# A change to a kernel

A Trainium2 kernel in raw Bass. Each change is traced through the code before it is run; then its result is given, and at the end why.

## The inputs

From the reference program:

~~~python
kernel_name = 'mk_audio_tower_d2_tok_audfeat512_r4_db443b'
~~~

The reference program's inputs, by name, type and shape:

~~~text
x: float32 [8, 4096, 128]
L0_tok_W: float32 [1, 128]
L0_tok_b: float32 [1]
L0_attn_ln_w: float32 [128]
L0_attn_Wc: float32 [128, 64]
L0_attn_Wqkv: float32 [64, 384]
L0_attn_Wreso: float32 [64, 16]
L0_attn_qn_w: float32 [32]
L0_attn_kn_w: float32 [32]
L0_attn_Wg: float32 [64, 128]
L0_attn_head_decay: float32 [4]
L0_attn_temperature: float32 [1]
L0_attn_Wp: float32 [128, 128]
L0_attn_mem_w: float32 [128]
L0_ffn_Wr: float32 [128, 8]
L0_ffn_br: float32 [8]
L0_ffn_W1: float32 [8, 128, 512]
L0_ffn_b1: float32 [8, 512]
L0_ffn_W2: float32 [8, 512, 128]
L0_ffn_b2: float32 [8, 128]
L1_attn_video_embeds: float32 [128, 64, 128]
L1_attn_Wq: float32 [128, 128]
L1_attn_bq: float32 [128]
L1_attn_Wk: float32 [128, 128]
L1_attn_bk: float32 [128]
L1_attn_Wv: float32 [128, 128]
L1_attn_bv: float32 [128]
L1_attn_Wo: float32 [128, 128]
L1_attn_bo: float32 [128]
L1_ffn_router_w: float32 [128, 8]
L1_ffn_w1: float32 [8, 128, 512]
L1_ffn_b1: float32 [8, 512]
L1_ffn_w2: float32 [8, 512, 128]
L1_ffn_b2: float32 [8, 128]
L1_ffn_gamma: float32 [8, 128]
L1_ffn_beta: float32 [8, 128]
~~~

## The kernel

This version passes the check below. Parts that the changes do not touch are left out, as marked.

~~~python
from contextlib import ExitStack
import numpy as np
import concourse.bass as bass
from concourse import mybir
F32 = mybir.dt.float32
F32R = mybir.dt.float32r
BF16 = mybir.dt.bfloat16
I32 = mybir.dt.int32
U32 = mybir.dt.uint32
ALU = mybir.AluOpType
ACT = mybir.ActivationFunctionType
X = mybir.AxisListType.X
ds = bass.ds
P = 128
B, S, D = 8, 4096, 128
BLOCK, TOP = 128, 16
L = S // BLOCK * TOP
N = B * L
G = N // P
# ... lines 20 to 23 left out
E, F = 8, 512
FC = F // P
# ... lines 26 to 30 left out
SUB = KC // P
SPARE = E * P
ROW = {1: D, 2: D + 2}
SLOT_TILES = {1: G + E, 2: 2 * G + E}
LN_EPS, RMS_EPS = 1e-5, 1e-6
# ... lines 36 to 39 left out
    block = np.zeros((P, H0, V1))
# ... lines 41 to 72 left out
class Steps:
    def __init__(self, engine, semaphore):
        self.engine, self.semaphore, self.base, self.k = engine, semaphore, 0, 0
    def mark(self, instruction):
        instruction.then_inc(self.semaphore, 1)
        self.k += 1
    def wait(self):
        self.engine.wait_ge(self.semaphore, self.base + self.k)
    def wait_apart(self, mark):
        self.wait()
        self.engine.memset(mark, 0.0)
    def then(self, instruction):
        self.mark(instruction)
        self.wait()
    def turn(self, i, per):
        self.outer, self.per = self.base + self.k, per
        self.base, self.k = self.outer + i * per, 0
    def end(self, turns):
        assert self.k == self.per, (self.k, self.per)
        self.base, self.k = self.outer + turns * self.per, 0
class Kept:
    def __init__(self, nc, ctx, has):
        def sb(n, s, d=F32):
            return ctx.enter_context(nc.sbuf_tensor(n, s, d))
# ... lines 97 to 103 left out
        self.result_dram = {k: nc.dram_tensor(f"result{k}", [SPARE + k * N, D], F32).ap() for k in SLOT_TILES}
    def until_attention(self, nc, ctx):
        def sb(n, s, d=F32):
            return ctx.enter_context(nc.sbuf_tensor(n, s, d))
        self.keys = sb("keys", [P, H1 * KEYS], F32R)
        self.values = sb("values", [P, H1, KEYS // P, DH1])
# ... lines 110 to 113 left out
        self.rows = sb("rows", [P, 2, TOP], U32)
# ... lines 115 to 135 left out
        def _(pool):
            pool.sem_clear(range(first.num, last.num + 1))
class LayerNorm:
    def __init__(self, nc, ctx, phase, scale=1.0, eps=LN_EPS):
        sb, _, sem = allocators(nc, ctx, phase)
        self.scale, self.eps = scale, eps
        self.stats, self.mv = sb("stats", [P, G, 6]), sb("mv", [P, G, 2])
        self.square, self.root = sb("square", [P, G]), sb("root", [P, G])
        self.steps, self.square_ready, self.root_ready = sem("norm_steps"), sem("square_ready"), sem("root_ready")
    def roots(self, pool, K, before=None):
# ... lines 146 to 151 left out
    def batch_root(self, pool, K, b):
        part = slice(b * TB, (b + 1) * TB)
        pool.wait_ge(self.square_ready, b + 1)
        inverse_root(pool, K, self.root[:, part], self.square[:, part]).then_inc(self.root_ready, 1)
    def batches(self, dve, hidden, rows, ready, ring=B, used=None, after=None, before=None):
        for b in range(B + 1):
# ... lines 158 to 162 left out
            if b > 0:
# ... lines 164 to 166 left out
                for g in range((b - 1) * TB, b * TB):
                    ins = dve.tensor_scalar(rows[:, g % (ring * TB), 0:D], hidden[:, g, :], self.mv[:, g, 0:1], self.root[:, g:g + 1],
                                            ALU.subtract, ALU.mult)
                ins.then_inc(ready, 1)
            if b < B:
# ... lines 172 to 175 left out
                part = slice(b * TB, (b + 1) * TB)
# ... lines 177 to 182 left out
def select_and_project(nc, a, K):
    with ExitStack() as ctx:
        sb, ps, sem = allocators(nc, ctx, "select")
# ... lines 186 to 207 left out
        consts_in, weights_in = sem("consts_in"), sem("weights_in")
# ... lines 209 to 216 left out
        weights_landed = 16 * (7 + 2 * H1 + 1 + 2)
        x_chunks = a["x"].rearrange("b (k t) d -> (b k) (t d)", t=BLOCK).rearrange("(f p) n -> f p n", p=P)
        emb_rows = a["L1_attn_video_embeds"].rearrange("v f d -> (v f) d").rearrange("(t p) d -> p t d", p=P)
        ident = K.const("ident")
# ... lines 221 to 255 left out
            def _(pool):
                pool.wait_ge(consts_in, 48)
                for c in range(1, CHUNKS, 2):
                    pool.wait_ge(x_in[c % 4], (c // 4 + 1) * 16)
                    pool.wait_ge(chunks_reduced, c + 1)
                    pool.tensor_tensor(prod[:, 1], xbuf[:, c % 4], wtok[:, None, :].to_broadcast(per_token), ALU.mult).then_inc(odd_products, 1)
                    if c > HALF:
                        if c == HALF + 1:
                            pool.wait_ge(rows_back, 16)
                        for g in range((c - HALF - 1) * 2, (c - HALF + 1) * 2):
                            gather_rows(pool, a, K, g, K.gathered)
# ... lines 267 to 377 left out
def retention(nc, a, K):
    with ExitStack() as ctx:
        sb, _, sem = allocators(nc, ctx, "retention")
        qk = sb("qk", [P, G, 2 * D])
        params = sb("params", [P, G, H0, 4])
        square = sb("square", [P, B * TB * 2 * H0])
# ... lines 384 to 399 left out
        rows_in = [sem(f"values_gates_in{i}") for i in range(2)]
# ... lines 401 to 408 left out
        ident = K.const("ident")
        with ExitStack() as inner:
# ... lines 411 to 416 left out
            RING = 2
            rows = sb1("rows", [P, RING * TB, D])
# ... lines 419 to 427 left out
            with nc.Block() as block:
                @block.sync
                def _(sp):
                    sp.dma_start(K.rows_dram.rearrange("(f p r) -> f p r", p=P, r=TOP)[1], K.rows[:, 1]).then_inc(rows_out, 16)
                    sp.wait_ge(rows_out, 16)
                    sp.dma_start(K.rowidx[:, G // 2:G], K.rows_dram.rearrange("(g p) -> p g", p=P)[:, G // 2:G],
                                 allow_slow_non_contiguous=True).then_inc(rows_back, 16)
                    for b in range(B):
                        sp.wait_ge(vg_kept, TB * (b + 1))
                        sp.dma_start(rows_dram[b], vg[:, b % 2].rearrange("p i d -> p (i d)")).then_inc(spilled[b % 2], 16)
                    for s in range(2):
                        sp.wait_ge(spilled[s], 16 * (B // 2))
                @block.gpsimd
                def _(pool):
                    for b in range(B):
                        norm.batch_root(pool, K, b)
                        if 1 <= b <= B // 2:
                            if b == 1:
                                pool.wait_ge(rows_back, 16)
                            late = b + B // 2 - 1
                            for g in range(late * TB, (late + 1) * TB):
                                gather_rows(pool, a, K, g, K.gathered_late[b - 1])
                @block.vector
                def _(dve):
# ... lines 452 to 482 left out
                        steps.then(dve.tensor_tensor(cld[:, 0].rearrange("p (i h) -> p i h", i=TB), K.const("steps")[:, :, None].to_broadcast([P, TB, H0]),
                                                     rate[:, 0:1, :].to_broadcast([P, TB, H0]), ALU.mult))
# ... lines 485 to 492 left out
                    def square_sums(b):
                        dve.wait_ge(qk_copied, 2 * (b + 1))
                        part = qk[:, b * TB:(b + 1) * TB, :].rearrange("p i d -> p (i d)")
# ... lines 496 to 518 left out
                def _(act):
                    def turned(b):
                        act.wait_ge(xnT_ready, b + 1)
                        if b > 0:
                            act.wait_ge(latent_ready, b)
                        act.activation(xnT[:], psT[:, b % 2, :], ACT.Copy).then_inc(xnT_copied, 1)
# ... lines 525 to 560 left out
                def _(pe):
                    pe.wait_ge(weights_ready, 4)
                    def turn_rows(b):
                        pe.wait_ge(xn_ready, b + 1)
                        if b > 1:
                            pe.wait_ge(xnT_copied, b - 1)
                        for i in range(TB):
                            mm = pe.transpose(psT[:, b % 2, i * P:(i + 1) * P], rows[:, (b % RING) * TB + i, :], ident)
                        mm.then_inc(xnT_ready, 1)
# ... lines 570 to 600 left out
        with ExitStack() as inner:
# ... lines 602 to 604 left out
            values = sb2("values", [P, 2, TB, H0, V1])
            swap = sb2("swap", [P, TB * 2 * D])
            turn = sb2("turn", [P, TB * 2 * D])
# ... lines 608 to 614 left out
            ms, root = sb2("ms", [P, 2, 2]), sb2("root", [P, 2, 2])
# ... lines 616 to 625 left out
            with nc.Block() as block:
                @block.sync
                def _(sp):
                    for b in range(B):
                        if b > 1:
                            sp.wait_ge(gr_ready, 2 * (b - 1))
                            sp.wait_ge(values_ready, b - 1)
                        sp.dma_start(vg[:, b % 2].rearrange("p i d -> p (i d)"), rows_dram[b]).then_inc(rows_in[b % 2], 16)
                @block.gpsimd
                def _(pool):
# ... lines 636 to 655 left out
                    def add_rows(p):
                        pool.wait_ge(y_read, p + 1)
                        rows = K.hidden[:, tile_of(p, 0):tile_of(p, 2), :]
# ... lines 659 to 701 left out
                def _(dve):
# ... lines 703 to 721 left out
                    def rotate(b):
# ... lines 723 to 726 left out
                        dve.tensor_tensor(turn[:], turn[:], swap[:], ALU.add).then_inc(added, 1)
                        dve.wait_ge(added, b + 1)
                        by_head = turn[:].rearrange("p (g d) -> p g d", d=DH0)
                        dve.tensor_tensor(by_head, by_head, square[:, b * CHUNK:(b + 1) * CHUNK, None].to_broadcast([P, CHUNK, DH0]), ALU.mult).then_inc(rotated, 1)
                    def finish_features(b):
                        s = b % 2
                        dve.wait_ge(rows_in[s], 16 * (b // 2 + 1))
# ... lines 734 to 738 left out
                        dve.scalar_tensor_tensor(rows_of(b), turn[:], 0.0, low[:], ALU.max, ALU.add).then_inc(features_ready, 1)
# ... lines 740 to 768 left out
                    def finish(p):
                        dve.wait_ge(y_ready, p + 1)
                        dve.wait_ge(gr_ready, p + 1)
                        dve.tensor_tensor(gr[:, p % 2].rearrange("p t d -> p (t d)"), psO[:, 1], gr[:, p % 2].rearrange("p t d -> p (t d)"), ALU.mult).then_inc(y_read, 1)
# ... lines 773 to 866 left out
        clear_semaphores(nc, rows_out, norm.root_ready)
def route_and_mix(nc, a, K, top, out=None):
    last = top == 2
    if last:
        names = {"router": "L1_ffn_router_w", "w1": "L1_ffn_w1", "b1": "L1_ffn_b1", "w2": "L1_ffn_w2", "b2": "L1_ffn_b2"}
    else:
        names = {"router": "L0_ffn_Wr", "w1": "L0_ffn_W1", "b1": "L0_ffn_b1", "w2": "L0_ffn_W2", "b2": "L0_ffn_b2"}
    tiles = SLOT_TILES[top]
    width = ROW[top]
    phase = f"moe{top}"
# ... lines 877 to 883 stand in the diff
        source, target = sb("source", [P, tiles], U32), sb("target", [P, tiles], U32)
        second = sb("second", [P, tiles])
        owner = sb("owner", [1, tiles], I32)
# ... lines 887 to 893 stand in the diff
            normed = sbr("normed", [P, G, width])
            router = sbr("router", [P, E])
            router_bias = sbr("router_bias", [P, E])
            normT = sbr("normT", [P, 2, L])
            logits = sbr("logits", [P, G, E])
            picked = [sbr(f"picked{k}", [P, G, E]) for k in range(top)]
            work, equal = sbr("work", [P, G, E]), sbr("equal", [P, G, E])
# ... lines 901 to 905 left out
            count, first, end = sbr("count", [P, E]), sbr("first", [P, E]), sbr("end", [P, E])
            pairs = sbr("pairs", [P, E, E])
            place = sbr("place", [P, G])
            passed = sbr("passed", [1, tiles, E])
            tile_expert = sbr("tile_expert", [1, tiles])
            PART, HOTS = 4, 2
            parts = top * G // PART
            slots, digits = sbr("slots", [P, top * G], U32), sbr("digits", [P, 2, top * G], U32)
            tile_of, lane_of = sbr("tile_of", [P, top * G]), sbr("lane_of", [P, top * G])
            lane_hot, tile_token = sbr("lane_hot", [P, HOTS, PART, P], F32R), sbr("tile_token", [P, HOTS, PART, tiles], F32R)
            token1, filled = sbr("token1", [P, tiles]), sbr("filled", [P, tiles])
# ... lines 917 to 925 left out
            lanes_ready, tokens_ready, hots_used = sem("lanes_ready"), sem("tokens_ready"), sem("hots_used")
            with nc.Block() as block:
                @block.sync
                def _(sp):
                    sp.dma_start(router[:], a[names["router"]]).then_inc(router_in, 16)
                    if last:
                        sp.dma_start(gamma[:].rearrange("p e d -> p (e d)"), everywhere(a["L1_ffn_gamma"].rearrange("e d -> (e d)"), E * D)).then_inc(weights_in, 16)
# ... lines 933 to 939 stand in the diff
                        sp.dma_start(b1[:, c, :], a[names["b1"]][:, c * P:(c + 1) * P].rearrange("e p -> p e"),
                                     allow_slow_non_contiguous=True).then_inc(weights_in, 16)
                    table = K.normed_dram[top].rearrange("(g p) d -> p g d", p=P)
                    if last:
                        sp.wait_ge(shares_kept, 2)
                    for q in range(4):
                        part = slice(q * (G // 4), (q + 1) * (G // 4))
                        sp.wait_ge(norm_ready, 2 * (q + 1))
                        sp.dma_start(table[:, part, :], normed[:, part, :]).then_inc(table_out, 16)
                    sp.wait_ge(table_out, 64)
                @block.scalar
                def _(act):
                    act.nop().then_inc(normT_copied, 2)
                    for b in range(B):
                        act.wait_ge(normT_ready, b + 1)
                        act.wait_ge(logits_ready, b + 1)
                        act.activation(normT[:, b % 2, :], psT[:, b % 2, :], ACT.Copy).then_inc(normT_copied, 1)
                    if last:
                        act.wait_ge(peaks_apart, 1)
                        act.activation(share[:, 1, :], share[:, 0, :], ACT.Exp).then_inc(gates_exped, 1)
                @block.gpsimd
                def _(pool):
                    norm.roots(pool, K)
                @block.tensor
                def _(pe):
                    pe.wait_ge(router_in, 16 if last else 32)
                    pe.nop().then_inc(logits_ready, 2)
                    def turn_rows(b):
                        pe.wait_ge(norm_ready, b + 1)
                        pe.wait_ge(normT_copied, b + 1)
                        for i in range(TB):
                            mm = pe.transpose(psT[:, b % 2, i * P:(i + 1) * P], normed[:, b * TB + i, 0:D], ident)
                        mm.then_inc(normT_ready, 1)
# ... lines 973 to 1001 left out
                def _(dve):
# ... lines 1003 to 1006 left out
                    steps.mark(dve.tensor_copy(before[:], K.const("before")))
                    steps.mark(dve.memset(all_ones[:], 1.0))
                    norm.batches(dve, K.hidden, normed, norm_ready)
                    dve.wait_ge(router_in, 16 if last else 32)
# ... lines 1011 to 1025 left out
                    if last:
                        dve.tensor_tensor(picks[:], picked[0][:], picked[1][:], ALU.add).then_inc(picks_ready, 1)
                        dve.tensor_tensor(share[:, 0, :], peak[:, 1, :], peak[:, 0, :], ALU.subtract).then_inc(peaks_apart, 1)
# ... lines 1029 to 1033 left out
                        dve.tensor_tensor(normed[:, :, D + 1], share[:, 1, :], share[:, 0, :], ALU.subtract).then_inc(shares_kept, 1)
# ... lines 1035 to 1064 left out
                    steps.then(dve.tensor_tensor(passed[:], K.const("lane")[0:1, 0:tiles, None].to_broadcast([1, tiles, E]),
                                                 end[0:1, None, :].to_broadcast([1, tiles, E]), ALU.is_ge))
                    steps.then(dve.tensor_reduce(tile_expert[:], passed[:], X, ALU.add))
                    steps.then(dve.tensor_scalar(tile_expert[:], tile_expert[:], float(E - 1), None, ALU.min))
                    steps.then(dve.tensor_copy(owner[:], tile_expert[:]))
                    spare = K.const("spare")[:, 0:tiles]
                    dve.wait_ge(hots_used, parts)
                    steps.then(dve.tensor_copy(token1[:], psI[:, 0, 0:tiles]))
                    if last:
                        steps.mark(dve.tensor_scalar(second[:], psI[:, 1, 0:tiles], 1.0, None, ALU.min))
                        steps.then(dve.tensor_tensor(token1[:], psI[:, 1, 0:tiles], token1[:], ALU.add))
                    steps.mark(dve.tensor_scalar(source[:], token1[:], -1.0, 0.0, ALU.add, ALU.max))
                    steps.then(dve.tensor_scalar(filled[:], token1[:], 1.0, None, ALU.min))
                    if last:
                        steps.then(dve.scalar_tensor_tensor(token1[:], second[:], float(N), token1[:], ALU.mult, ALU.add))
                    steps.then(dve.scalar_tensor_tensor(token1[:], token1[:], float(SPARE - 1), spare, ALU.add, ALU.subtract))
                    steps.then(dve.tensor_tensor(token1[:], token1[:], filled[:], ALU.mult))
# ... lines 1082 to 1256 stand in the diff
    with ExitStack() as inner:
        sbb, _, sem = allocators(nc, inner, phase + "back")
        back = sbb("back", [P, 2, G, D])
        back_in, added, stored = [sem(f"back_in{q}") for q in range(4)], sem("added"), sem("stored")
        QT = G // 4
        with nc.Block() as block:
            @block.sync
            def _(sp):
                for q in range(4):
                    part = slice(q * QT, (q + 1) * QT)
                    for k in range(2):
                        tokens = K.result_dram[2][SPARE + k * N:SPARE + (k + 1) * N, :].rearrange("(g p) d -> p g d", p=P)
                        sp.dma_start(back[:, k, part, :], tokens[:, part, :]).then_inc(back_in[q], 16)
                rows_out = out.rearrange("b (i p) d -> p (b i) d", p=P)
                for q in range(4):
                    part = slice(q * QT, (q + 1) * QT)
                    sp.wait_ge(added, 2 * (q + 1))
                    sp.dma_start(rows_out[:, part, :], K.hidden[:, part, :]).then_inc(stored, 16)
                sp.wait_ge(stored, 64)
            @block.vector
            def _(dve):
                for q in range(4):
                    part = slice(q * QT, (q + 1) * QT)
                    dve.wait_ge(back_in[q], 32)
                    for k in range(2):
                        rows = K.hidden[:, part, :]
                        dve.tensor_tensor(rows, rows, back[:, k, part, :], ALU.add).then_inc(added, 1)
                        dve.wait_ge(added, q * 2 + k + 1)
def cross_attention(nc, a, K):
    with ExitStack() as ctx:
        sb, ps, sem = allocators(nc, ctx, "cross")
        ident = K.const("ident")
# ... lines 1289 to 1301 left out
        with ExitStack() as inner:
            sbn, psn, _ = allocators(nc, inner, "crossnorm")
            norm = LayerNorm(nc, inner, "crossnorm")
            rows = sbn("rows", [P, G, D])
# ... lines 1306 to 1308 left out
            with nc.Block() as block:
                @block.sync
                def _(sp):
                    tokens = K.result_dram[1][SPARE:SPARE + N, :].rearrange("(g p) d -> p g d", p=P)
                    for b in range(B):
                        part = slice(b * TB, (b + 1) * TB)
                        sp.dma_start(back[:, part, :], tokens[:, part, :]).then_inc(back_in[b], 16)
                @block.vector
                def _(dve):
                    def landed(b):
                        dve.wait_ge(rows_added, b + 1)
                    dve.memset(qT[:, B * L:(B + 1) * L], 0.0).then_inc(tail_set, 1)
                    dve.tensor_copy(ident_r[:], ident).then_inc(tail_set, 1)
                    norm.batches(dve, K.hidden, rows, norm_ready, before=landed)
                @block.gpsimd
                def _(pool):
                    def add_rows(b):
                        part = slice(b * TB, (b + 1) * TB)
                        pool.wait_ge(back_in[b], 16)
                        pool.tensor_tensor(K.hidden[:, part, :], K.hidden[:, part, :], back[:, part, :], ALU.add).then_inc(rows_added, 1)
                    norm.roots(pool, K, add_rows)
                @block.tensor
                def _(pe):
                    for b in range(B):
                        pe.wait_ge(norm_ready, b + 1)
                        pe.wait_ge(normT_copied, b + 1)
                        for i in range(TB):
                            mm = pe.transpose(psT[:, b % 2, i * P:(i + 1) * P], rows[:, b * TB + i, :], ident)
                        mm.then_inc(normT_ready, 1)
                @block.scalar
                def _(act):
                    act.nop().then_inc(normT_copied, 2)
                    with act.Fori(0, B // 2) as it:
                        for s in range(2):
                            b = it * 2 + s
                            act.wait_ge(normT_ready, b + 1)
                            act.activation(qT[:, ds(b * L, L)], psT[:, s, :], ACT.Copy).then_inc(normT_copied, 1)
        with ExitStack() as inner:
# ... lines 1347 to 1353 left out
            turned = sba("turned", [P, 2, SUB, H1, 2, P])
# ... lines 1355 to 1368 left out
                return shifted_on[SHIFTED_BY[j]].index(j) + 1
            def per_step(j):
                return len(shifted_on[SHIFTED_BY[j]])
            def steps_of(engine, step):
                def run(i, p):
                    for s in range(FIRST):
                        step(i, p, s, s % 4, s // 4)
# ... lines 1376 to 1384 stand in the diff
                    step(B // 2, 0, s, s % 4, s // 4)
            def index(i, p, s):
                return (i * 2 + p) * STEPS + s
            def quarter(i, p, q):
                return (i * 2 + p) * (STEPS // 4) + q
            def exists(n):
                return not isinstance(n, int) or 0 <= n < B * STEPS
            def videos(ap):
                return ap.rearrange("p (v f) -> p v f", f=FR)
            with nc.Block() as block:
                @block.sync
                def _(sp):
                    keys = K.keys[:].rearrange("p (part n) -> p part n", part=2)
                    def load(slot, c, uses):
                        if uses is not None:
                            sp.wait_ge(logits_ready, uses * 8)
                        for h in range(H1):
                            for part in range(2):
                                sp.dma_start(key_ring[part * DH1:(part + 1) * DH1, slot, h, :].bitcast(F32),
                                             keys[head_rows(h), part, ds(c * KC, KC)].bitcast(F32)).then_inc(keys_in[slot], 16)
                        if uses is not None:
                            sp.wait_ge(chunks_mixed, uses * 2)
                        sp.dma_start(value_ring[:, slot].rearrange("p h t e -> p h (t e)"),
                                     K.values[:, :, ds(c * SUB, SUB), :].rearrange("p h t e -> p h (t e)")).then_inc(values_in[slot], 16)
# ... lines 1409 to 1418 left out
                def _(pe):
# ... lines 1420 to 1444 left out
                    def mix(n, q, k, run, first):
# ... lines 1446 to 1448 left out
                        if first:
                            pe.wait_ge(run_copied, run + 1)
# ... lines 1451 to 1456 left out
                    def step(i, p, s, k, q4):
                        n, run = index(i, p, s), i * 2 + p
                        q = quarter(i, p, q4)
                        early = s if isinstance(s, int) else None
                        if exists(n):
                            if early == 0:
                                pe.wait_ge(q_highs, run * 2 + 2)
                                pe.wait_ge(q_lows, run * 2 + 2)
# ... lines 1465 to 1479 left out
                        if exists(n) and early in (1, 3):
                            if early == 3:
                                pe.wait_ge(q_lows, run * 2 + 3)
# ... lines 1483 to 1490 left out
                def _(dve):
                    def low(p, h, count):
                        dve.wait_ge(q_highs, count)
                        dve.scalar_tensor_tensor(q_low[p][h][:], psQ[:], K.bq2[:, h:h + 1], q_high[p][h][:].bitcast(F32),
                                                 ALU.add, ALU.subtract).then_inc(q_lows, 1)
# ... lines 1496 to 1500 left out
                    def subtract(n, parity, pair, reused):
# ... lines 1502 to 1513 left out
                    def invert(n, parity):
                        chunk = slice(4 * parity, 4 * parity + 4)
                        dve.wait_ge(summed, 2 * n + 2)
                        dve.reciprocal(scales[:, chunk, :], sums[:, chunk, :]).then_inc(scales_ready, 1)
# ... lines 1518 to 1534 left out
                def _(act):
# ... lines 1536 to 1538 left out
                    def exponentials(n, parity, pair):
                        for j in (2 * pair, 2 * pair + 1):
# ... lines 1541 to 1547 left out
                            else:
                                act.wait_ge(maxima_ready, 2 * n + (pair + 1))
                                for v in range(VC):
                                    video = slice(v * FR, (v + 1) * FR)
                                    ins = act.activation(into[:, video], psL[:, j, video], ACT.Exp, bias=maxima[:, j, v:v + 1].bitcast(F32))
                                ins.then_inc(exped, 1)
                    def copy_turned(n, parity, pair):
                        for j in (2 * pair, 2 * pair + 1):
                            h, t = unit(j)
                            act.wait_ge(turned_ready, 4 * n + (j + 1))
                            act.activation(turned[:, parity, :, h, t, :],
                                           psT[:, j % 2, :].rearrange("p (k q) -> p k q", k=SUB), ACT.Copy).then_inc(turned_copied, 1)
# ... lines 1560 to 1596 left out
        with ExitStack() as inner:
            _, pso, _ = allocators(nc, inner, "crossout")
            psY = pso("psY", [P, 2, H1, 512])
            bias_added, out_ready, out_added = sem("bias_added"), sem("out_ready"), sem("out_added")
            with nc.Block() as block:
                @block.gpsimd
                def _(pool):
                    for b in range(B):
                        rows = K.hidden[:, b * TB:(b + 1) * TB, :]
                        pool.tensor_tensor(rows, rows, K.bo_all[:, None, :].to_broadcast([P, TB, D]), ALU.add).then_inc(bias_added, 1)
                @block.tensor
                def _(pe):
                    for b in range(B):
                        if b > 1:
                            pe.wait_ge(out_added, b - 1)
                        for m in range(TB // H1):
                            for side in range(2):
                                at = b * L + side * (L // 2) + m * P
                                for h in range(H1):
                                    mm = pe.matmul(psY[:, b % 2, h, m * D:(m + 1) * D], mixedT[head_rows(h), at:at + P], K.wo2[head_rows(h), side, :],
                                                   start=(side == 0), stop=(side == 1), skip_group_check=True)
                        mm.then_inc(out_ready, 1)
                @block.vector
                def _(dve):
                    for b in range(B):
                        dve.wait_ge(bias_added, b + 1)
                        dve.wait_ge(out_ready, b + 1)
                        rows = K.hidden[:, b * TB:(b + 1) * TB, :].rearrange("p (h m) d -> p h (m d)", h=H1)
                        dve.tensor_tensor(rows, rows, psY[:, b % 2, :, 0:TB // H1 * D], ALU.add).then_inc(out_added, 1)
def audio_tower(nc, a, out):
    with ExitStack() as ctx:
        K = Kept(nc, ctx, a)
# ... lines 1629 to 1651 left out
~~~

## The check

Each version is built for the chip and then run in the instruction-level simulator with its race detector on. The run must end, and the outputs must be finite and agree with the reference within bounds. A version can fail by a data race, a semaphore race, a deadlock, NaN or inf, wrong values, a read of memory that it has not written, or a refusal by the build. The simulator fills memory that was never written with NaN and refuses most reads of bytes that still belong to an earlier tile.

## Change 1, to the kernel above

~~~diff
--- before.py
+++ after.py
@@ -877,7 +877,6 @@
     with ExitStack() as ctx:
         sb, ps, sem = allocators(nc, ctx, phase)
         ident = K.const("ident")
-        w1 = sb("w1", [P, E, F])
         w2 = sb("w2", [P, E, FC, D])
         b1 = sb("b1", [P, FC, E])
         b2 = sb("b2", [P, E, D])
@@ -887,7 +886,7 @@
         if last:
             gamma, beta = sb("gamma", [P, E, D]), sb("beta", [P, E, D])
         router_in, weights_in, bias_set = sem("router_in"), sem("weights_in"), sem("bias_set")
-        weights_landed = 16 * ((2 if last else 0) + 3 + FC)
+        weights_landed = 16 * ((2 if last else 0) + 2 + FC)
         with ExitStack() as inner:
             sbr, psr, _ = allocators(nc, inner, phase + "route")
             norm = LayerNorm(nc, inner, phase + "norm")
@@ -933,7 +932,6 @@
                         sp.dma_start(beta[:].rearrange("p e d -> p (e d)"), everywhere(a["L1_ffn_beta"].rearrange("e d -> (e d)"), E * D)).then_inc(weights_in, 16)
                     else:
                         sp.dma_start(router_bias[:], everywhere(a["L0_ffn_br"], E)).then_inc(router_in, 16)
-                    sp.dma_start(w1[:], a[names["w1"]].rearrange("e d f -> d e f")).then_inc(weights_in, 16)
                     sp.dma_start(w2[:], a[names["w2"]].rearrange("e (c p) d -> p e c d", p=P)).then_inc(weights_in, 16)
                     sp.dma_start(b2[:].rearrange("p e d -> p (e d)"), everywhere(a[names["b2"]].rearrange("e d -> (e d)"), E * D)).then_inc(weights_in, 16)
                     for c in range(FC):
@@ -1082,175 +1080,173 @@
                     steps.then(dve.tensor_tensor(target[:], token1[:], spare, ALU.add))
         with ExitStack() as inner:
             sbe, pse, _ = allocators(nc, inner, phase + "mix")
-            RING = 8
+            RING, KEEP, HELD, W1S = 8, 5, 3, 4
+            used = tiles - 1
             assert RING <= E
             rows = sbe("rows", [P, RING, width])
-            KEEP = 4 if last else 2
             rowsT = sbe("rowsT", [P, KEEP, P])
-            w1_tile = sbe("w1_tile", [P, 2, F])
-            hidT = sbe("hidT", [P, 2, F])
+            w1_tile = sbe("w1_tile", [P, W1S, F])
+            hidT = sbe("hidT", [P, HELD, F])
             result = sbe("result", [P, RING, D])
-            stats, mv = sbe("stats", [P, 6]), sbe("mv", [P, 2, 2])
-            square, root, pause = sbe("square", [P, 2]), sbe("root", [P, 2]), sbe("pause", [P, 1])
-            inverse, scale = sbe("inverse", [P, 1]), sbe("scale", [P, 2])
-            psX = pse("psX", [P, 2, 512])
-            psH, psY = pse("psH", [P, 2, F]), pse("psY", [P, 2, 512])
+            ROOTS = 4
+            stats, mv = sbe("stats", [P, 2, 6]), sbe("mv", [P, ROOTS, 2])
+            square, root = sbe("square", [P, ROOTS]), sbe("root", [P, ROOTS])
+            inverse, scale = sbe("inverse", [P, ROOTS]), sbe("scale", [P, RING])
+            psX = pse("psX", [P, HELD, 512])
+            psH, psY = pse("psH", [P, HELD, F]), pse("psY", [P, 2, 512])
             rows_in = [sem(f"rows_in{i}") for i in range(RING)]
+            w1_in = [sem(f"w1_in{i}") for i in range(W1S)]
             result_out = [sem(f"result_out{i}") for i in range(RING)]
-            rowsT_ready, rowsT_copied, w1_copied = sem("rowsT_ready"), sem("rowsT_copied"), sem("w1_copied")
+            rowsT_ready, rowsT_copied = sem("rowsT_ready"), sem("rowsT_copied")
             hid_ready, hidT_done = sem("hid_ready"), sem("hidT_done")
-            mixed_ready, mixed_used, result_ready, mix_steps = sem("mixed_ready"), sem("mixed_used"), sem("result_ready"), sem("mix_steps")
-            square_ready, root_ready = sem("mix_square_ready"), sem("mix_root_ready")
-            turns = tiles // RING
-            MARKS = 6 if last else 0
-            def experts(engine, first, n):
-                _, values = nc.values_load_multi_w_load_instructions(owner[0:1, ds(first, n)], engines=(engine.engine,),
+            mixed_ready, mixed_used, result_ready = sem("mixed_ready"), sem("mixed_used"), sem("result_ready")
+            mix_steps, finish_steps = sem("mix_steps"), sem("finish_steps")
+            square_ready, root_ready, scaled, rows_used = sem("mix_square_ready"), sem("mix_root_ready"), sem("mix_scaled"), sem("rows_used")
+            def expert(engine, t):
+                _, values = nc.values_load_multi_w_load_instructions(owner[0:1, t:t + 1], engines=(engine.engine,),
                                                                      min_val=0, max_val=E - 1,
                                                                      skip_runtime_bounds_check_because="the counts are held to 0 to E - 1 where they are made")
-                return list(values)
+                return list(values)[0]
+            def turned(t):
+                return psX[:, t % HELD, 0:P]
             with nc.Block() as block:
+                @block.sync
+                def _(sp):
+                    for t in range(used):
+                        e = expert(sp, t)
+                        if t >= W1S:
+                            sp.wait_ge(hid_ready, t - W1S + 1)
+                        sp.dma_start(w1_tile[:, t % W1S, :], a[names["w1"]].rearrange("e d f -> (e d) f")[ds(e * D, D), :]).then_inc(w1_in[t % W1S], 16)
                 @block.gpsimd
                 def _(pool):
                     def gather(t):
                         pool.indirect_dma_start(rows[:, t % RING, :], None, K.normed_dram[top],
                                                 bass.IndirectOffsetOnAxis(ap=source[:, t:t + 1], axis=0)).then_inc(rows_in[t % RING], 16)
+                    def scatter(t):
+                        pool.wait_ge(result_ready, t + 1)
+                        pool.indirect_dma_start(K.result_dram[top], bass.IndirectOffsetOnAxis(ap=target[:, t:t + 1], axis=0),
+                                                result[:, t % RING, :], None).then_inc(result_out[t % RING], 16)
+                    BEHIND = 4 if last else 2
                     for t in range(RING):
                         gather(t)
-                    for t in range(tiles):
-                        pool.wait_ge(result_ready, t + 1)
-                        if t + RING < tiles:
+                    for t in range(used + BEHIND):
+                        if t + RING < used:
+                            pool.wait_ge(rows_used if last else rowsT_ready, t + 1)
                             gather(t + RING)
-                        pool.indirect_dma_start(K.result_dram[top], bass.IndirectOffsetOnAxis(ap=target[:, t:t + 1], axis=0),
-                                                result[:, t % RING, :], None).then_inc(result_out[t % RING], 16)
+                        if t >= BEHIND:
+                            scatter(t - BEHIND)
                     for n in range(RING):
-                        pool.wait_ge(result_out[n], 16 * turns)
+                        pool.wait_ge(result_out[n], 16 * len(range(n, used, RING)))
                 @block.tensor
                 def _(pe):
-                    def turn_rows(s, turn):
-                        pe.wait_ge(rows_in[s], (turn + 1) * 16)
-                        pe.transpose(psX[:, s % 2, 0:P], rows[:, s, 0:D], ident).then_inc(rowsT_ready, 1)
-                    def first_product(t, s, bank_used):
-                        pe.wait_ge(w1_copied, t + 1)
-                        if bank_used:
-                            pe.wait_ge(hidT_done, t - 1)
+                    def turn_rows(t):
+                        pe.wait_ge(rows_in[t % RING], 16 * (t // RING + 1))
+                        if t >= HELD:
+                            pe.wait_ge(rowsT_copied, t - HELD + 1)
+                        pe.transpose(turned(t), rows[:, t % RING, 0:D], ident).then_inc(rowsT_ready, 1)
+                    def first_product(t):
+                        pe.wait_ge(rowsT_copied, t + 1)
+                        pe.wait_ge(w1_in[t % W1S], 16 * (t // W1S + 1))
+                        if t >= HELD:
+                            pe.wait_ge(hidT_done, t - HELD + 1)
                         for c in range(FC):
                             part = slice(c * P, (c + 1) * P)
-                            mm = pe.matmul(psH[:, s % 2, part], w1_tile[:, s % 2, part], rowsT[:, s % KEEP, :],
+                            mm = pe.matmul(psH[:, t % HELD, part], w1_tile[:, t % W1S, part], rowsT[:, t % KEEP, :],
                                            start=True, stop=True, skip_group_check=True)
                         mm.then_inc(hid_ready, 1)
-                    def second_product(t, s, e, bank_used):
+                    def second_product(t):
+                        e = expert(pe, t)
                         pe.wait_ge(hidT_done, t + 1)
-                        if bank_used:
+                        if t >= 2:
                             pe.wait_ge(mixed_used if last else result_ready, t - 1)
                         for c in range(FC):
-                            mm = pe.matmul(psY[:, s % 2, 0:D], hidT[:, s % 2, c * P:(c + 1) * P],
+                            mm = pe.matmul(psY[:, t % 2, 0:D], hidT[:, t % HELD, c * P:(c + 1) * P],
                                            w2[:].rearrange("p e c d -> p (e c d)")[:, ds(e * (FC * D) + c * D, D)],
                                            start=(c == 0), stop=(c == FC - 1 and not last))
                         if last:
-                            mm = pe.matmul(psY[:, s % 2, 0:D], rowsT[:, s % KEEP, :], ident, start=False, stop=True)
+                            mm = pe.matmul(psY[:, t % 2, 0:D], rowsT[:, t % KEEP, :], ident, start=False, stop=True)
                         mm.then_inc(mixed_ready, 1)
-                    def turn(first, it, opening, closing):
-                        for s in range(RING):
-                            t = first + s
-                            pe.wait_ge(rowsT_copied, t + 1)
-                            if s < RING - 1:
-                                turn_rows(s + 1, it)
-                            elif not closing:
-                                turn_rows(0, it + 1)
-                            first_product(t, s, s >= 2 or not opening)
-                            if s >= 2 or not opening:
-                                second_product(t - 2, (s - 2) % RING, experts(pe, t - 2, 1)[0], s >= 4 or not opening)
                     pe.wait_ge(weights_in, weights_landed)
-                    turn_rows(0, 0)
-                    turn(0, 0, True, False)
-                    with pe.Fori(1, turns - 1) as it:
-                        turn(it * RING, it, False, False)
-                    turn((turns - 1) * RING, turns - 1, False, True)
-                    second_product(tiles - 2, RING - 2, experts(pe, tiles - 2, 1)[0], True)
-                    second_product(tiles - 1, RING - 1, experts(pe, tiles - 1, 1)[0], True)
+                    for t in range(2):
+                        turn_rows(t)
+                    for t in range(used + 2):
+                        if t + 2 < used:
+                            turn_rows(t + 2)
+                        if t < used:
+                            first_product(t)
+                        if t >= 2:
+                            second_product(t - 2)
                 @block.scalar
                 def _(act):
-                    def rows_copy(t, s, e):
+                    def rows_copy(t):
                         act.wait_ge(rowsT_ready, t + 1)
-                        act.activation(rowsT[:, s % KEEP, :], psX[:, s % 2, 0:P], ACT.Copy).then_inc(rowsT_copied, 1)
-                        act.activation(w1_tile[:, s % 2, :], w1[:].rearrange("p e f -> p (e f)")[:, ds(e * F, F)], ACT.Copy).then_inc(w1_copied, 1)
-                    def activate(t, s, e, used):
+                        if t >= KEEP:
+                            act.wait_ge(mixed_ready if last else hid_ready, t - KEEP + 1)
+                        act.activation(rowsT[:, t % KEEP, :], turned(t), ACT.Copy).then_inc(rowsT_copied, 1)
+                    def activate(t):
+                        e = expert(act, t)
                         act.wait_ge(hid_ready, t + 1)
-                        if used:
-                            act.wait_ge(mixed_ready, t - 1)
+                        if t >= HELD:
+                            act.wait_ge(mixed_ready, t - HELD + 1)
                         flat = b1[:].rearrange("p c e -> p (c e)")
                         for c in range(FC):
-                            ins = act.activation(hidT[:, s % 2, c * P:(c + 1) * P], psH[:, s % 2, c * P:(c + 1) * P], ACT.Relu,
+                            ins = act.activation(hidT[:, t % HELD, c * P:(c + 1) * P], psH[:, t % HELD, c * P:(c + 1) * P], ACT.Relu,
                                                  bias=flat[:, ds(e + c * E, 1)])
                         ins.then_inc(hidT_done, 1)
-                    def deviation(t, s):
-                        if last:
-                            act.wait_ge(square_ready, t + 1)
-                            act.activation(root[:, s % 2:s % 2 + 1], square[:, s % 2:s % 2 + 1], ACT.Sqrt).then_inc(root_ready, 1)
+                    def deviation(t):
+                        act.wait_ge(square_ready, t + 1)
+                        act.activation(root[:, t % ROOTS:t % ROOTS + 1], square[:, t % ROOTS:t % ROOTS + 1], ACT.Sqrt).then_inc(root_ready, 1)
+                    def weigh(t):
+                        act.wait_ge(scaled, t + 1)
+                        res = result[:, t % RING, :]
+                        act.activation(res, res, ACT.Copy, scale=scale[:, t % RING:t % RING + 1]).then_inc(result_ready, 1)
+                    ROOT_AT, WEIGH_AT = 4, 6
                     act.wait_ge(weights_in, weights_landed)
-                    e = experts(act, 0, RING)
-                    rows_copy(0, 0, e[0])
-                    for s in range(1, RING):
-                        rows_copy(s, s, e[s])
-                        activate(s - 1, s - 1, e[s - 1], s >= 3)
-                        if s >= 3:
-                            deviation(s - 3, s - 3)
-                    with act.Fori(1, turns) as it:
-                        for s in range(RING):
-                            t = it * RING + s
-                            e = experts(act, t - 1, 2)
-                            rows_copy(t, s, e[1])
-                            activate(t - 1, s - 1, e[0], True)
-                            deviation(t - 3, s + 1)
-                    e = experts(act, tiles - 1, 1)
-                    activate(tiles - 1, 1, e[0], True)
-                    for s in range(3):
-                        deviation(tiles - 3 + s, s + 1)
+                    for t in range(used + (WEIGH_AT if last else 1)):
+                        if t < used:
+                            rows_copy(t)
+                        if 1 <= t <= used:
+                            activate(t - 1)
+                        if last and 0 <= t - ROOT_AT < used:
+                            deviation(t - ROOT_AT)
+                        if last and t >= WEIGH_AT:
+                            weigh(t - WEIGH_AT)
                 @block.vector
                 def _(dve):
-                    steps = Steps(dve, mix_steps)
+                    steps, later = Steps(dve, mix_steps), Steps(dve, finish_steps)
                     def of_expert(table, e):
                         return table[:].rearrange("p e d -> p (e d)")[:, ds(e * D, D)]
-                    def begin(t, s, e, turn):
-                        res, mixed = result[:, s, :], psY[:, s % 2, 0:D]
+                    def begin(t, e):
+                        s, r = t % RING, t % ROOTS
+                        res = result[:, s, :]
                         dve.wait_ge(mixed_ready, t + 1)
-                        if turn is not None:
-                            dve.wait_ge(result_out[s], turn * 16)
-                        if not last:
-                            dve.tensor_tensor(res, mixed, of_expert(b2, e), ALU.add).then_inc(result_ready, 1)
-                            return
-                        ins = dve.tensor_tensor(res, mixed, of_expert(b2, e), ALU.add)
-                        ins.then_inc(mixed_used, 1)
-                        dve.wait_ge(mixed_used, t + 1)
-                        steps.mark(dve.bn_stats(stats[:], res))
-                        steps.wait_apart(pause[:])
-                        steps.then(dve.bn_aggr(mv[:, s % 2, :], stats[:]))
-                        dve.tensor_scalar(square[:, s % 2:s % 2 + 1], mv[:, s % 2, 1:2], RMS_EPS, None, ALU.add).then_inc(square_ready, 1)
-                    def finish(t, s, e):
+                        if t >= RING:
+                            dve.wait_ge(result_out[s], 16 * (t // RING))
+                        dve.tensor_tensor(res, psY[:, t % 2, 0:D], of_expert(b2, e), ALU.add).then_inc(mixed_used if last else result_ready, 1)
                         if not last:
                             return
-                        res = result[:, s, :]
+                        dve.scalar_tensor_tensor(scale[:, s:s + 1], second[:, t:t + 1], rows[:, s, D + 1:D + 2], rows[:, s, D:D + 1],
+                                                 ALU.mult, ALU.add).then_inc(rows_used, 1)
+                        dve.wait_ge(mixed_used, t + 1)
+                        steps.then(dve.bn_stats(stats[:, t % 2, :], res))
+                        steps.then(dve.bn_aggr(mv[:, r, :], stats[:, t % 2, :]))
+                        dve.tensor_scalar(square[:, r:r + 1], mv[:, r, 1:2], RMS_EPS, None, ALU.add).then_inc(square_ready, 1)
+                    def finish(t, e):
+                        r = t % ROOTS
+                        res = result[:, t % RING, :]
                         dve.wait_ge(root_ready, t + 1)
-                        steps.mark(dve.reciprocal(inverse[:], root[:, s % 2:s % 2 + 1]))
-                        steps.mark(dve.scalar_tensor_tensor(scale[:, s % 2:s % 2 + 1], second[:, ds(t, 1)], rows[:, s, D + 1:D + 2], rows[:, s, D:D + 1], ALU.mult, ALU.add))
-                        steps.then(dve.scalar_tensor_tensor(res, res, mv[:, s % 2, 0:1], of_expert(gamma, e), ALU.subtract, ALU.mult))
-                        steps.then(dve.scalar_tensor_tensor(res, res, inverse[:], of_expert(beta, e), ALU.mult, ALU.add))
-                        dve.tensor_scalar(res, res, scale[:, s % 2:s % 2 + 1], None, ALU.mult).then_inc(result_ready, 1)
+                        later.mark(dve.reciprocal(inverse[:, r:r + 1], root[:, r:r + 1]))
+                        later.then(dve.scalar_tensor_tensor(res, res, mv[:, r, 0:1], of_expert(gamma, e), ALU.subtract, ALU.mult))
+                        dve.scalar_tensor_tensor(res, res, inverse[:, r:r + 1], of_expert(beta, e), ALU.mult, ALU.add).then_inc(scaled, 1)
+                    FINISH_AT = 2
                     dve.wait_ge(weights_in, weights_landed)
-                    e = experts(dve, 0, RING)
-                    for s in range(RING):
-                        begin(s, s, e[s], None)
-                        if s > 0:
-                            finish(s - 1, s - 1, e[s - 1])
-                    with dve.Fori(1, turns) as it:
-                        steps.turn(it - 1, RING * MARKS)
-                        for s in range(RING):
-                            t = it * RING + s
-                            e = experts(dve, t - 1, 2)
-                            begin(t, s, e[1], it)
-                            finish(t - 1, (s - 1) % RING, e[0])
-                    steps.end(turns - 1)
-                    finish(tiles - 1, RING - 1, experts(dve, tiles - 1, 1)[0])
+                    owners = []
+                    for t in range(used + (FINISH_AT if last else 0)):
+                        if t < used:
+                            owners.append(expert(dve, t))
+                            begin(t, owners[t])
+                        if last and t >= FINISH_AT:
+                            finish(t - FINISH_AT, owners[t - FINISH_AT])
         if last:
             add_back(nc, K, phase, out)
 def add_back(nc, K, phase, out):
@@ -1376,9 +1372,7 @@
                     with engine.Fori(0, (STEPS - FIRST) // 4) as it:
                         for k in range(4):
                             step(i, p, it * 4 + (FIRST + k), k, it + FIRST // 4)
-                for p in range(2):
-                    run(0, p)
-                with engine.Fori(1, B // 2) as i:
+                for i in range(B // 2):
                     for p in range(2):
                         run(i, p)
                 for s in range(LAG):
~~~

### Trace

1. Hunks.
- Resident `w1` removed; `weights_landed` counts 2 instead of 3.
- The `w1` load on `weights_in` removed.
- Mix phase: `used = tiles - 1`; `rowsT` has 5 slots, `w1_tile` 4, `hidT`, `psX` and `psH` 3 each; `mv`, `square`, `root` and `inverse` 4, `scale` 8. New semaphores `w1_in`, `scaled`, `rows_used`, `finish_steps`; `w1_copied` goes. Loops are unrolled.
- New SP block loads `w1` per tile; Pool scatters `BEHIND`; PE turns two tiles ahead; ACT gains `weigh`; DVE finishes two tiles late.
- Cross attention: the outer `Fori` becomes a Python loop.

2. Constants. L = 32·16 = 512, N = 4096, G = 32. `tiles` is 40 or 72, `used` 39 or 71. DMAs on `weights_in`: gamma and beta (last), w2, b2, four b1. That is 6 or 8, matching `16 * ((2 if last else 0) + 2 + FC)`.

3. Is the dropped tile ever filled? The padded count is the sum over experts of ceil(count/128). With 4096 rows it is below 32 + 8, so at most 39; for top 2 at most 71. This assumes `first` and `end` round up by ceil, and those lines are left out. Spare targets of the skipped tile are not read: both readers start at `SPARE`.

4. Space and operands. PSUM takes 3 + 3 + 2 = 8 banks, the full count, with the route pools closed. SBUF loses 16 KiB of `w1` and gains about 4 + 2 + 1.5 KiB. The `w1` source `(e d) f` sliced `ds(e * D, D)` is [128, 512], matching `w1_tile[:, slot, :]`. `expert(sp, t)` reads `owner`, written by DVE in the previous block. `weigh` is an SBUF Copy with an fp32 `[P, 1]` scale, which the Trainium skill ("ScalarE: Activation LUTs") lists as a permitted pointer operand.

5. `w1_tile`. The load for t waits `hid_ready >= t - 3`, which is `first_product(t-4)`, the last reader of the slot. For t = 4 it needs 1. The reader waits `w1_in[t % 4] >= 16 * (t // 4 + 1)`; at t = 70 slot 2 has had 18 loads, 288. One load per semaphore is in flight.

6. `rows`. For top 1, gather(t+8) waits `rowsT_ready >= t+1`, the transpose of t, the only reader. For top 2 it waits `rows_used >= t+1`, the `scale` op in `begin(t)`. That op follows `mixed_ready >= t+1`, and `second_product(t)` descends from transpose(t) through `rowsT_copied`. Both readers are covered.

7. PE and ACT rings.
- `psX[t%3]`: `turn_rows(t)` waits `rowsT_copied >= t-2`, the copy of t-3.
- `rowsT[t%5]`: `rows_copy(t)` waits `mixed_ready` (last) or `hid_ready >= t-4`, the last reader of t-5.
- `psH[t%3]`: waits `hidT_done >= t-2`.
- `hidT[t%3]`: `activate(t)` waits `mixed_ready >= t-2`, `second_product(t-3)`.
- `psY[t%2]`: waits `mixed_used` or `result_ready >= t-1`, both on the add of `begin(t-2)`.
Each slot is its own bank, so these waits also keep engines apart by bank.

8. `result[t%8]`. `begin(t)` waits `result_out[s] >= 16 * (t // 8)`; at t = 8 that is scatter(0). The scatter waits `result_ready >= t+1`, from `weigh(t)` when last. `weigh` waits `scaled`; `finish`'s first write follows the waited `bn_stats` of `begin`. The closing count for n = 7, `used` 71, is `len(range(7, 71, 8))` = 8 scatters, 128.

9. `scale[s]`. The write carries `rows_used`, and `weigh(t)` waits only on `scaled`. Is the write complete? The Trainium skill ("PSUM — Partial Sum Buffer") gives the Vector queue as strict FIFO, but "VectorE: DVE Perf Modes" warns that same-engine visibility needs a semaphore. Here `steps.then(bn_stats)` is issued after the `scale` op and is waited on, and `scaled` for t comes two trips later, behind further waited marks. The overwrite in `begin(t+8)` follows `result_out`, hence `weigh(t)`.

10. Small rings on DVE.
- `stats[t%2]`: `bn_aggr(t)` is waited before trip t+2.
- `mv[t%4]`: rewritten in trip t+4; readers are the `square` op of trip t and the `later.then` op of trip t+2, which is waited. The `square` op is known complete through `root_ready >= t+1`.
- `square[t%4]`: rewritten in trip t+4, after `finish(t)` waited `root_ready >= t+1`.
- `inverse[t%4]`: the reciprocal is marked and `later.then` waits for both marks, 2 per trip. Its reader carries `scaled`; the rewrite in `finish(t+4)` has many waited marks between.

11. `root[t%4]` across engines. ACT's `deviation(t+4)` overwrites what the reciprocal of `finish(t)` reads. It waits `square_ready >= t+5`, raised in `begin(t+4)`, DVE trip t+4. `finish(t)` ran in trip t+2 and `later.then` waited for the reciprocal there. So `square_ready >= t+5` orders the overwrite after the read.

12. Deadlock, last layer. PE trip u: turn(u+2), first(u), second(u-2). ACT trip u: copy(u), activate(u-1), deviation(u-4), weigh(u-6). DVE trip u: begin(u), finish(u-2).
- turn(u+2) needs copy(u-1), ACT trip u-1; first(u) needs copy(u), which needs turn(u) from PE trip u-2 and second(u-5) from trip u-3.
- second(u-2) needs activate(u-2), ACT trip u-1, and begin(u-4), DVE trip u-4.
- activate(u-1) needs first(u-1) and second(u-4), PE trips u-1 and u-2.
- deviation(u-4) needs DVE trip u-4, whose begin needs PE trip u-2. DVE reaches it after finish(u-7), needing deviation(u-7), ACT trip u-3.
- weigh(u-6) needs finish(u-6), DVE trip u-4, which needs deviation(u-6), ACT trip u-2.
- Pool trip v: gather(v+8) needs begin(v); scatter(v-4) needs weigh(v-4), ACT trip v+2, whose copy(v+2) needs gather(v+2), issued at Pool trip v-6.
- turn(u+2) needs Pool trip u-6, after scatter(u-11), ACT trip u-5.
- begin(u) needs scatter(u-8), Pool trip u-4: begin(u-4) and ACT trip u-2. begin(u) itself follows PE trip u+2, so this is earlier.
Every edge points backward. Tails: ACT runs to trip 76, weigh(70); DVE to 72, finish(70); Pool to 74, scatter(70).

13. Deadlock, first layer. Pool trip v needs turn(v) and begin(v-2), PE trip v, which needs gather(v+2) from Pool trip v-6. begin(u) needs scatter(u-8), Pool trip u-6. ACT ends at trip 39 with activate(38). No cycle forms.

14. Values. The result is ((res − mean)·gamma)·inverse + beta, then times `scale`, as before. `owners[t-2]` stays live over two trips; up to 71 loaded values per engine are traced, and register allocation is not among the printed lines.

15. Cross attention. `run(i, p)` is called for i = 0..3, the same sequence. With i an int, `exists(n)` now tests bounds for integer s: n = (2i+p)·STEPS + s lies inside 0..B·STEPS − 1, and lagged indices are negative only at i = 0, which was already static. The step bodies are partly left out.

16. Weighing. No printed line gives a certain fault. The riskiest new access is the overwrite of `root[t%4]`, closed by `act.wait_ge(square_ready, t + 1)` together with `later.then`; next is the `scale` read in `weigh`, closed only indirectly. Register pressure at build and the unseen padding remain. The forecast is a pass.

Verdict before the run: it passes the check (chance of passing: 66 in 100).

### Result

The version passed the check. It also gave the right result on a Trainium2 chip.

## Why change 1 passed

A near version failed with a data race:

~~~text
PsumBankConflict: PSUM bank conflict (core 0): PE WRITE(moe1mix_psX) and the earlier Activation READ(moe1mix_psX) both use PSUM bank 0, partitions 0-31, and nothing orders them: the earlier instruction is Activation instruction #271 and engine PE is only synchronized with Activation instructions through #270.
Prior Instruction I-5855 : ACT Activation wait:S[moe1_rowsT_ready]>=1 out=[dt.float32@moe1mix_rowsT_set:[[640, 128], [1, 128]]] in=[dt.float32@moe1mix_psX_set:[[1024, 128], [1, 128]], 0, 1, 0] func=ActivationFunctionType.Copy  update:S[moe1_rowsT_copied]++1
[cut]
~~~

From that version to this one (the hunks that bear on the fault; one other is left out):

~~~diff
--- before.py
+++ after.py
@@ -1093,6 +1093,6 @@
             square, root = sbe("square", [P, ROOTS]), sbe("root", [P, ROOTS])
             inverse, scale = sbe("inverse", [P, ROOTS]), sbe("scale", [P, RING])
-            psX = pse("psX", [P, 2, 2, 256])
-            psH, psY = pse("psH", [P, HELD, F]), pse("psY", [P, HELD, 512])
+            psX = pse("psX", [P, HELD, 512])
+            psH, psY = pse("psH", [P, HELD, F]), pse("psY", [P, 2, 512])
             rows_in = [sem(f"rows_in{i}") for i in range(RING)]
             w1_in = [sem(f"w1_in{i}") for i in range(W1S)]
@@ -1109,5 +1109,5 @@
                 return list(values)[0]
             def turned(t):
-                return psX[:, t % 2, t // 2 % 2, 0:P]
+                return psX[:, t % HELD, 0:P]
             with nc.Block() as block:
                 @block.sync
@@ -1142,6 +1142,6 @@
                     def turn_rows(t):
                         pe.wait_ge(rows_in[t % RING], 16 * (t // RING + 1))
-                        if t >= 4:
-                            pe.wait_ge(rowsT_copied, t - 3)
+                        if t >= HELD:
+                            pe.wait_ge(rowsT_copied, t - HELD + 1)
                         pe.transpose(turned(t), rows[:, t % RING, 0:D], ident).then_inc(rowsT_ready, 1)
                     def first_product(t):
@@ -1158,12 +1158,12 @@
                         e = expert(pe, t)
                         pe.wait_ge(hidT_done, t + 1)
-                        if t >= HELD:
-                            pe.wait_ge(mixed_used if last else result_ready, t - HELD + 1)
+                        if t >= 2:
+                            pe.wait_ge(mixed_used if last else result_ready, t - 1)
                         for c in range(FC):
-                            mm = pe.matmul(psY[:, t % HELD, 0:D], hidT[:, t % HELD, c * P:(c + 1) * P],
+                            mm = pe.matmul(psY[:, t % 2, 0:D], hidT[:, t % HELD, c * P:(c + 1) * P],
                                            w2[:].rearrange("p e c d -> p (e c d)")[:, ds(e * (FC * D) + c * D, D)],
                                            start=(c == 0), stop=(c == FC - 1 and not last))
                         if last:
-                            mm = pe.matmul(psY[:, t % HELD, 0:D], rowsT[:, t % KEEP, :], ident, start=False, stop=True)
+                            mm = pe.matmul(psY[:, t % 2, 0:D], rowsT[:, t % KEEP, :], ident, start=False, stop=True)
                         mm.then_inc(mixed_ready, 1)
                     pe.wait_ge(weights_in, weights_landed)
~~~

The tightest place is `psX`, which PE writes two tiles ahead of the ACT copy. With `pse("psX", [P, HELD, 512])` each slot is 512 fp32, a whole bank. `turn_rows(t)` waits `rowsT_copied >= t - HELD + 1`, the copy of tile t-3, the last reader of that bank. For t = 3 that is 1, the copy of tile 0.

The near version packed four slots into two banks: `[P, 2, 2, 256]`, indexed `psX[:, t % 2, t // 2 % 2, 0:P]`. Tiles 0 and 2 then share bank 0 at columns 0 and 256. Its wait, `if t >= 4`, guarded the address only, so `turn_rows(2)` had no wait on `rowsT_copied`. The message names the ACT read I-5855, waiting `rowsT_ready>=1`, the copy of tile 0. The message gives the other access as a PE write to `psX` in bank 0, with its instruction cut off. By the printed lines it is the transpose of tile 2, since every later write to that bank comes after PE has waited for `rowsT_copied >= 1`.

The rule stands in the Trainium skill ("PSUM — Partial Sum Buffer"): two engines must be kept apart by bank and quadrant, not by address, and disjoint columns of one bank still collide on trn2. The message applies the same rule. The third `psX` bank is paid for by `psY` going from 3 banks to 2, with its wait tightened to `t - 1`; the total stays 3 + 3 + 2 = 8.

The trace in hindsight. The forecast was right. Step 7 decided it: one bank per slot, and `turn_rows(t)` waiting on the copy of t-3; step 4 counted the 8 banks.

The edges of step 12 hold on a recount. The one inexact count is in step 4: "gains about 4 + 2 + 1.5 KiB" holds for `w1_tile` (4) and `hidT` (2) in both layers, but `rowsT` grows 1.5 KiB only for top 1 (2 to 5 slots) and 0.5 KiB in the last layer (4 to 5 slots).

Steps 3, 14 and 15 rested on left-out lines. The result settles register pressure, and the dropped tile for these inputs.

To carry over. When a PSUM ring is resized or PE is moved further ahead of the engine that reads its output, map every slot to its bank, and check that the PE wait covers the last reader of that bank, not only of the same columns.
